# A change to a kernel

A Trainium2 kernel in raw Bass. Each change is traced through the code before it is run; then its result is given, and at the end why.

## The inputs

From the reference program:

~~~python
kernel_name = 'mk_metaformer_d1_conv_nchw256_59b277'
_drawn_inputs = setup_inputs
def setup_inputs(seed: int = 0):
    np.random.seed(seed)
    _w = jnp.asarray
    def _rec_inputs():
        import jax
        import jax.numpy as jnp
        _gk = jax.random.key(seed)
        x = -0.000929 + 1 * jax.random.normal(jax.random.fold_in(_gk, 1), (4, 256, 32, 32), jnp.float32)
        return x
    x = _rec_inputs()
    def _L0_conv_setup():
        import jax, jax.numpy as jnp
        import numpy as np
        RATE_NUM = 8
        MAX_RATE = 256
        C = 256
        key = jax.random.key(seed)
        k1, k2, k3, k4 = jax.random.split(key, 4)
        B, H, W = (4, 32, 32)
        x = jax.random.normal(k1, (B, MAX_RATE, H, W), dtype=jnp.float32)
        indexes = jax.random.randint(k2, (B * H * W,), 0, RATE_NUM, dtype=jnp.int64)
        std = np.sqrt(1.0 / 3.0) / np.sqrt(C)
        weight = jax.random.normal(k3, (RATE_NUM, MAX_RATE, C), dtype=jnp.float32) * std
        bound = 1.0 / np.sqrt(RATE_NUM)
        bias = jax.random.uniform(k4, (RATE_NUM, C), dtype=jnp.float32, minval=-bound, maxval=bound)
        return {'x': x, 'indexes': indexes, 'weight': weight, 'bias': bias}
    _L0_conv_all = _L0_conv_setup()
    _L0_conv_in = {k: v for k, v in _L0_conv_all.items() if k in ('indexes', 'weight', 'bias', )}
    del _L0_conv_all
    def _L0_ffn_setup():
        import jax, jax.numpy as jnp
        import numpy as np
        D_MODEL = 256
        N_EXPERTS = 16
        HIDDEN = 512
        SCALE = 0.02
        key = jax.random.key(seed)
        ks = jax.random.split(key, 5)
        x = jax.random.normal(ks[0], (4, 8192, D_MODEL), dtype=jnp.float32)
        gate_w = jax.random.normal(ks[1], (D_MODEL, N_EXPERTS), dtype=jnp.float32) * SCALE
        gate_b = jnp.zeros((N_EXPERTS,), dtype=jnp.float32)
        w1 = jax.random.normal(ks[2], (N_EXPERTS, D_MODEL, HIDDEN), dtype=jnp.float32) * SCALE
        w2 = jax.random.normal(ks[3], (N_EXPERTS, D_MODEL, HIDDEN), dtype=jnp.float32) * SCALE
        w3 = jax.random.normal(ks[4], (N_EXPERTS, HIDDEN, D_MODEL), dtype=jnp.float32) * SCALE
        return {'x': x, 'gate_w': gate_w, 'gate_b': gate_b, 'w1': w1, 'w2': w2, 'w3': w3}
    _L0_ffn_all = _L0_ffn_setup()
    _L0_ffn_in = {k: v for k, v in _L0_ffn_all.items() if k in ('gate_w', 'gate_b', 'w1', 'w2', 'w3', )}
    del _L0_ffn_all
    return {
        "x": x,
        "L0_conv_indexes": _L0_conv_in["indexes"],
        "L0_conv_weight": _L0_conv_in["weight"],
        "L0_conv_bias": _L0_conv_in["bias"],
        "L0_ffn_gate_w": _L0_ffn_in["gate_w"],
        "L0_ffn_gate_b": _L0_ffn_in["gate_b"],
        "L0_ffn_w1": _L0_ffn_in["w1"],
        "L0_ffn_w2": _L0_ffn_in["w2"],
        "L0_ffn_w3": _L0_ffn_in["w3"],
    }
def setup_inputs(seed=0):
    import zlib
    import numpy as np
    out = dict(_drawn_inputs(seed))
    spreads = {'L0_ffn_gate_b': (0.0, 0.8)}
    factors = {'L0_ffn_gate_w': 4.275, 'L0_ffn_w1': 3.938, 'L0_ffn_w2': 3.893, 'L0_ffn_w3': 3.893}
    for name, (base, spread) in spreads.items():
        noise = np.random.default_rng([zlib.crc32(name.encode()), seed]).standard_normal(out[name].shape)
        drawn = base * np.exp(spread * noise) if base else spread * noise
        out[name] = jnp.asarray(drawn.astype(out[name].dtype))
    for name, factor in factors.items():
        out[name] = (out[name] * factor).astype(out[name].dtype)
    return out
~~~

## The kernel

This version passes the check below. Parts that the changes do not touch are left out, as marked.

~~~python
from contextlib import ExitStack
import concourse.bass as bass
from concourse import mybir
F32 = mybir.dt.float32
I32 = mybir.dt.int32
U32 = mybir.dt.uint32
ALU = mybir.AluOpType
ACT = mybir.ActivationFunctionType
AX = mybir.AxisListType
P = 128
B, C, L = 4, 256, 1024
TOK = B * L
R = 8
E, HID = 16, 512
CC = C // P
HC = HID // P
TA = TOK // P
SB = (TOK - R) // P + R
SE = (2 * TOK - E) // P + E
CAP = TOK + P
ROW = C + 4
RING = 2
WE = 2 * CC * HID + HC * C
INVALID = 1.0e6
EPS_C, EPS_T = 1e-6, 1e-5
class Step:
    def __init__(self, n, h, p):
        self.n, self.h, self.p = n, h, p
def need(eng, sem, value):
    if isinstance(value, int) and value <= 0:
        return
    eng.wait_ge(sem, value)
def pipeline(eng, steps, unroll, lead, lag, body):
    def iteration(base, u):
        def at(k):
            d, p = divmod(u - k, unroll)
            if isinstance(base, int):
                n = base * unroll + u - k
                return Step(n, base + d, p) if 0 <= n < steps else None
            return Step(base * unroll + (u - k), base + d, p)
        body(at)
    first = -(-lag // unroll) + 1
    last = (steps - lead) // unroll
    for i in range(-lead, first * unroll):
        iteration(i // unroll, i % unroll)
    if last > first:
        with eng.Fori(first, last) as h:
            for u in range(unroll):
                iteration(h, u)
    for i in range(max(last, first) * unroll, steps + lag):
        iteration(i // unroll, i % unroll)
def metaformer_layer(nc, x, indexes, conv_w, conv_b, gate_w, gate_b, w1, w2, w3, out):
    with ExitStack() as ctx:
        def sb(name, shape, dt=F32):
            return ctx.enter_context(nc.sbuf_tensor(name, shape, dt))
        def psum(name, shape):
            return ctx.enter_context(nc.psum_tensor(name, shape, F32))
        def sem(name):
            return ctx.enter_context(nc.semaphore(name))
        def scratch(name, rows, cols):
            return nc.dram_tensor(name, (rows, cols), F32, kind="Internal").ap()
# ... lines 62 to 65 left out
        ident = sb("ident", [P, P])
        before = sb("before", [P, P])
        ones = sb("ones", [P, P])
# ... lines 69 to 76 left out
        eps_c = sb("eps_c", [P, 1])
        eps_t = sb("eps_t", [P, 1])
        cw = sb("cw", [P, CC, R, C])
        cb = sb("cb", [1, R, C])
        gw = sb("gw", [P, CC, E])
        gb = sb("gb", [P, E])
        ring = sb("ring", [P, RING, WE])
        idx_i = sb("idx_i", [TA, P], I32)
        idx_f = sb("idx_f", [TA, P])
        idx_t = sb("idx_t", [P, TA, 1])
# ... lines 87 to 106 left out
        c_cmp = sb("c_cmp", [P, SB, R])
        c_sel = sb("c_sel", [P, SB])
        c_sel_i = sb("c_sel_i", [P, SB], I32)
        x_in = sb("x_in", [P, 4, CC, P])
        a_row = sb("a_row", [P, 8, ROW])
        a_pi = sb("a_pi", [P, 8, 1], I32)
        a_st = sb("a_st", [P, 8, 6])
        a_mv = sb("a_mv", [P, 8, 2])
        a_sd = sb("a_sd", [P, 8, 1])
        b_row = sb("b_row", [P, 4, ROW])
# ... lines 117 to 140 left out
        e_t2 = sb("e_t2", [P, E], I32)
        e_tf = sb("e_tf", [P, E])
        e_inc = sb("e_inc", [P, E])
        e_inc_i = sb("e_inc_i", [P, E], I32)
        e_cmp = sb("e_cmp", [P, SE, E])
        e_cmt = sb("e_cmt", [P, SE, E])
        e_of = sb("e_of", [P, SE])
        e_clip = sb("e_clip", [P, SE])
        e_st = sb("e_st", [P, SE])
        e_j = sb("e_j", [P, SE])
        e_real = sb("e_real", [P, SE])
        e_j2 = sb("e_j2", [P, SE])
        e_adr = sb("e_adr", [P, SE])
        e_ad2 = sb("e_ad2", [P, SE])
        e_clip_i = sb("e_clip_i", [P, SE], I32)
        e_slot_i = sb("e_slot_i", [P, SE], I32)
        e_adr_i = sb("e_adr_i", [P, SE], I32)
        f_row = sb("f_row", [P, 4, ROW])
        f_k1 = sb("f_k1", [P, 4, 1])
        f_sg = sb("f_sg", [P, 4, 1])
        f_ds = sb("f_ds", [P, 4, 1])
        f_di = sb("f_di", [P, 4, 1], I32)
        f_th = sb("f_th", [P, 4, 1])
        f_g = sb("f_g", [P, 4, 1])
        f_xT = sb("f_xT", [P, 2, C])
        f_sil = sb("f_sil", [P, 2, HID])
        f_hid = sb("f_hid", [P, 2, HID])
        f_hT = sb("f_hT", [P, 2, HID])
        f_y = sb("f_y", [P, 4, C])
        t_tok = sb("t_tok", [P, TA, C])
        o_y1 = sb("o_y1", [P, 4, C])
        o_y2 = sb("o_y2", [P, 4, C])
        o_s = sb("o_s", [P, 4, C])
        o_r = sb("o_r", [P, 4, C])
        o_T = cw[:, 0].rearrange("p r n -> p (r n)").rearrange("p (b c t l) -> p b c t l", b=2, c=CC, t=4)
        ps_x = [psum(f"ps_x{i}", [P, 512]) for i in range(2)]
        ps_c = [psum(f"ps_c{i}", [P, 512]) for i in range(2)]
# ... lines 178 to 180 left out
        ps_h1, ps_h2, ps_hT = ps_t[0], ps_t[1], ps_g
# ... lines 182 to 184 left out
        cw_in, gw_in = sem("cw_in"), sem("gw_in")
# ... lines 186 to 205 left out
        totals, et = sem("totals"), sem("et")
        pads_known, table_known = sem("pads_known"), sem("table_known")
        pads_sent = sem("pads_sent")
        w_in = [sem(f"w_in{i}") for i in range(RING)]
        w_ready = sem("w_ready")
        f_in = [sem(f"f_in{i}") for i in range(4)]
        f_kd, f_sgd, f_dsd, f_did = sem("f_kd"), sem("f_sgd"), sem("f_dsd"), sem("f_did")
        f_thd, f_gd = sem("f_thd"), sem("f_gd")
        f_xtr, f_xcp, f_h1d, f_h2d = sem("f_xtr"), sem("f_xcp"), sem("f_h1d"), sem("f_h2d")
        f_sild, f_hidd, f_htr, f_hcp = sem("f_sild"), sem("f_hidd"), sem("f_htr"), sem("f_hcp")
        f_ymm, f_yd = sem("f_ymm"), sem("f_yd")
        f_sent = [sem(f"f_sent{i}") for i in range(4)]
        t_back = sem("t_back")
# ... lines 219 to 221 left out
        def value(eng, n):
            return n if isinstance(n, int) else nc.snap(n, engines=[eng.engine])
        def own_wait(eng):
            eng.wait_ge(consts, 1)
        x_v = x.rearrange("b (c p) h w -> b p c (h w)", p=P)
        out_v = out.rearrange("b (c p) h w -> b p c (h w)", p=P)
        w1_ring = ring[:, :, 0:CC * HID].rearrange("p s (c n) -> p s c n", c=CC)
        w2_ring = ring[:, :, CC * HID:2 * CC * HID].rearrange("p s (c n) -> p s c n", c=CC)
        w3_ring = ring[:, :, 2 * CC * HID:WE].rearrange("p s (c n) -> p s c n", c=HC)
        w1_v = w1.rearrange("e (c p) n -> e p c n", p=P)
        w2_v = w2.rearrange("e (c p) n -> e p c n", p=P)
        w3_v = w3.rearrange("e (c p) n -> e p c n", p=P)
        block = ctx.enter_context(nc.Block())
        @block.sync
        def _(sp):
            sp.dma_start(idx_i[:], indexes.rearrange("(t p) -> t p", p=P)).then_inc(idx_in, 16)
            def load_x(b, t, n, h):
                if not isinstance(n, int) or n >= 4:
                    need(sp, a_tr, n - 3)
                sp.dma_start(x_in[:, t % 4], x_v[b, :, :, t * P:(t + 1) * P]).then_inc(x_ready[t % 4], 16)
            for t in range(4):
                load_x(0, t, t, 0)
            for c in range(CC):
                sp.dma_start(cw[:, c], conv_w[:, c * P:(c + 1) * P, :].rearrange("r p n -> p r n")).then_inc(cw_in, 16)
            sp.dma_start(cb[:], conv_b.rearrange("(a r) n -> a r n", a=1)).then_inc(cw_in, 16)
            sp.dma_start(gw[:], gate_w.rearrange("(c p) e -> p c e", p=P)).then_inc(gw_in, 16)
            sp.dma_start(gb[:], gate_b.rearrange("(a e) -> a e", a=1).to_broadcast([P, E])).then_inc(gw_in, 16)
            sp.wait_ge(consts, 1)
# ... lines 250 to 258 left out
            with sp.Fori(1, B) as b:
                for t in range(8):
                    load_x(b, t, b * 8 + t, b * 2 + t // 4)
            def load_expert(e, slot):
                sp.dma_start(w1_ring[:, slot], w1_v[e]).then_inc(w_in[slot], 16)
                sp.dma_start(w2_ring[:, slot], w2_v[e]).then_inc(w_in[slot], 16)
                sp.dma_start(w3_ring[:, slot], w3_v[e]).then_inc(w_in[slot], 16)
            for e in range(RING):
                load_expert(e, e)
            for i in range(8):
                sp.wait_ge(a_sent[i], 16 * (TA // 8))
            def conv_rows_in(at):
                j = at(-3)
                if j:
                    need(sp, b_tsum, j.n - 3)
                    need(sp, b_took, j.n - 3)
                    sp.dma_start(b_row[:, j.p], conv_rows[bass.ds(j.n * P, P), :]).then_inc(b_in[j.p], 16)
                j = at(0)
                if j:
                    need(sp, b_tsum, j.n + 1)
                    sp.dma_start(t_rows[bass.ds(j.n * P, P), :], b_t[:, j.p]).then_inc(t_out[j.p], 16)
            pipeline(sp, SB, 4, 3, 0, conv_rows_in)
            for e in range(RING):
                sp.wait_ge(w_in[e], 48)
                sp.sem_inc(w_ready, 1)
            sp.wait_ge(table_known, 1)
            with sp.Fori(1, E // RING) as q:
                for u in range(RING):
                    last = sp.value_load(e_inc_i[0:1, bass.ds(q * RING + (u - RING), 1)], min_val=1, max_val=SE)
                    sp.wait_ge(f_ymm, last)
                    load_expert(bass.ds(q * RING + u, 1), u)
                    sp.wait_ge(w_in[u], q * 48 + 48)
                    sp.sem_inc(w_ready, 1)
            for i in range(4):
                sp.wait_ge(f_sent[i], 16 * ((SE + 3 - i) // 4))
            def y_in(at):
                j = at(-3)
                if j:
                    need(sp, o_rd, j.n - 3)
                    sp.dma_start(o_y1[:, j.p], y_rows[bass.ds(j.n * P, P), :]).then_inc(o_in[j.p], 16)
                    sp.dma_start(o_y2[:, j.p], y_rows[bass.ds(j.n * P + TOK, P), :]).then_inc(o_in[j.p], 16)
            pipeline(sp, TA, 4, 3, 0, y_in)
        @block.gpsimd
        def _(pool):
# ... lines 303 to 329 left out
            def scatter_conv(at):
                j = at(2)
                if j:
                    done = value(pool, j.n + 1)
                    own_wait(pool)
                    pool.wait_ge(a_copied, done)
                    pool.wait_ge(a_meta, done)
                    pool.indirect_dma_start(
                        out=conv_rows,
                        out_offset=bass.IndirectOffsetOnAxis(ap=a_pi[:, j.p], axis=0),
                        in_=a_row[:, j.p], in_offset=None).then_inc(a_sent[j.p], 16)
# ... lines 341 to 357 left out
            for e in range(E + 1):
                pool.indirect_dma_start(
                    out=ffn_rows, out_offset=bass.IndirectOffsetOnAxis(ap=e_pad[:, e:e + 1], axis=0),
                    in_=pad_row[:], in_offset=None).then_inc(pads_sent, 16)
            for i in range(4):
                pool.wait_ge(t_out[i], 16 * ((SB + 3 - i) // 4))
            def scatter_y(at):
                j = at(1)
                if j:
                    done = value(pool, j.n + 1)
                    own_wait(pool)
                    pool.wait_ge(f_did, done)
                    pool.wait_ge(f_yd, done)
                    pool.indirect_dma_start(
                        out=y_rows, out_offset=bass.IndirectOffsetOnAxis(ap=f_di[:, j.p], axis=0),
                        in_=f_y[:, j.p], in_offset=None, bounds_check=2 * TOK - 1,
                        oob_is_err=False).then_inc(f_sent[j.p], 16)
            for t in range(TA):
                pool.indirect_dma_start(
                    out=t_tok[:, t], out_offset=None, in_=t_rows,
                    in_offset=bass.IndirectOffsetOnAxis(ap=c_pos_i[:, t:t + 1], axis=0)).then_inc(t_back, 16)
            pipeline(pool, SE, 4, 0, 1, scatter_y)
        @block.tensor
        def _(pe):
            pe.wait_ge(consts, 18)
            pe.wait_ge(rt, 1)
            pe.transpose(ps_x[0][:, 0:TA], idx_f[:], ident[0:TA, 0:TA]).then_inc(idx_tr, 1)
            pe.wait_ge(rt, 3)
            hot = c_one[:].rearrange("p t r -> p (t r)")
            pe.matmul(ps_c[0][:, 0:TA * R], before[:], hot, start=True, stop=True)
            pe.matmul(ps_t[0][:, 0:TA * R], ones[:], hot, start=True, stop=True).then_inc(rank_c, 1)
            def transpose_x(at):
                j = at(0)
                if j:
                    pe.wait_ge(x_ready[j.p], j.h * 16 + 16)
                    need(pe, a_copied, j.n - 1)
                    for c in range(CC):
                        last = pe.transpose(ps_x[j.p % 2][:, c * P:(c + 1) * P],
                                            x_in[:, j.p, c], ident[:])
                    last.then_inc(a_tr, 1)
# ... lines 398 to 401 left out
            def conv_and_gate(at):
                j = at(0)
                if j:
                    r = pe.value_load(c_sel_i[0:1, bass.ds(j.n, 1)], min_val=0, max_val=R - 1)
                    acc = ps_c[j.p % 2][:, 0:C]
                    need(pe, b_tsum, j.n - 1)
                    pe.matmul(acc, ones[0:1, :], cb[:, bass.ds(r, 1), :].rearrange("p a n -> p (a n)"),
                              start=True, stop=False)
                    pe.wait_ge(b_xcp, j.n + 1)
                    for c in range(CC):
# ... lines 412 to 450 left out
            pe.matmul(ps_r[:, 0:E], ones[:], b_acc[:, (SB - 1) % 4], start=True,
                      stop=True).then_inc(totals, 1)
            pe.wait_ge(table_known, 1)
            pe.wait_ge(b_tsum, SB)
            def expert(at):
                j = at(-1)
                if j:
                    pe.wait_ge(f_in[j.p], j.h * 16 + 16)
                    need(pe, f_xcp, j.n - 1)
                    for c in range(CC):
                        last = pe.transpose(ps_x[j.p % 2][:, c * P:(c + 1) * P],
                                            f_row[:, j.p, c * P:(c + 1) * P], ident[:])
                    last.then_inc(f_xtr, 1)
                j = at(0)
                if j:
                    e = pe.value_load(e_clip_i[0:1, bass.ds(j.n, 1)], min_val=0, max_val=E - 1)
                    slot = pe.value_load(e_slot_i[0:1, bass.ds(j.n, 1)], min_val=0, max_val=RING - 1)
                    pe.wait_ge(w_ready, e + 1)
                    pe.wait_ge(f_xcp, j.n + 1)
                    need(pe, f_sild, j.n)
                    for c in range(CC):
                        last = pe.matmul(ps_h1[:], f_xT[:, j.p % 2, c * P:(c + 1) * P],
                                         w1_ring[:, bass.ds(slot, 1), c].rearrange("p a n -> p (a n)"),
                                         start=(c == 0), stop=(c == CC - 1))
                    last.then_inc(f_h1d, 1)
                i = at(1)
                if i:
                    pe.wait_ge(f_hidd, i.n + 1)
                    need(pe, f_hcp, i.n)
                    for c in range(HC):
                        last = pe.transpose(ps_hT[:, c * P:(c + 1) * P], f_hid[:, i.p % 2, c * P:(c + 1) * P], ident[:])
                    last.then_inc(f_htr, 1)
                if j:
                    need(pe, f_hidd, j.n)
                    for c in range(CC):
                        last = pe.matmul(ps_h2[:], f_xT[:, j.p % 2, c * P:(c + 1) * P],
                                         w2_ring[:, bass.ds(slot, 1), c].rearrange("p a n -> p (a n)"),
                                         start=(c == 0), stop=(c == CC - 1))
                    last.then_inc(f_h2d, 1)
                if i:
                    slot_i = pe.value_load(e_slot_i[0:1, bass.ds(i.n, 1)], min_val=0, max_val=RING - 1)
                    pe.wait_ge(f_hcp, i.n + 1)
                    need(pe, f_yd, i.n - 1)
                    for c in range(HC):
                        last = pe.matmul(ps_c[i.p % 2][:, 0:C], f_hT[:, i.p % 2, c * P:(c + 1) * P],
                                         w3_ring[:, bass.ds(slot_i, 1), c].rearrange("p a n -> p (a n)"),
                                         start=(c == 0), stop=(c == HC - 1))
                    last.then_inc(f_ymm, 1)
            pipeline(pe, SE, 4, 1, 1, expert)
            def transpose_out(at):
                j = at(0)
                if j:
                    pe.wait_ge(o_rd, j.n + 1)
                    need(pe, o_cp, j.n - 1)
                    for c in range(CC):
                        last = pe.transpose(ps_t[j.p % 2][:, c * P:(c + 1) * P],
                                            o_r[:, j.p, c * P:(c + 1) * P], ident[:])
                    last.then_inc(o_tr, 1)
            pipeline(pe, TA, 4, 0, 0, transpose_out)
        @block.scalar
        def _(act):
# ... lines 512 to 553 left out
                    need(act, b_rstd, j.n - 3)
                    nc.scalar.activation(b_sd[:, j.p], b_mv[:, j.p, 1:2], ACT.Sqrt, bias=eps_t[:]).then_inc(b_std, 1)
            pipeline(act, SB, 4, 1, 2, rows_b)
            act.wait_ge(table_known, 1)
            act.wait_ge(pads_sent, 16 * (E + 1))
            for i in range(4):
                act.wait_ge(b_sent[i], 32 * ((SB + 3 - i) // 4))
            def expert_act(at):
                j = at(-2)
                if j:
                    adr = act.value_load(e_adr_i[0:1, bass.ds(j.n, 1)], min_val=0, max_val=E * CAP)
                    need(act, f_xtr, j.n - 3)
                    need(act, f_did, j.n - 3)
                    need(act, f_thd, j.n - 3)
                    act.dma_start(f_row[:, j.p], ffn_rows[bass.ds(adr, P), :]).then_inc(f_in[j.p], 16)
                j = at(0)
                if j:
                    act.wait_ge(f_h1d, j.n + 1)
                    need(act, f_hidd, j.n - 1)
                    nc.scalar.activation(f_sil[:, j.p % 2], ps_h1[:], ACT.Silu).then_inc(f_sild, 1)
                    act.wait_ge(f_sgd, j.n + 1)
                    need(act, f_gd, j.n - 3)
                    nc.scalar.activation(f_th[:, j.p], f_row[:, j.p, C + 3:C + 4], ACT.Tanh,
                                         scale=f_sg[:, j.p]).then_inc(f_thd, 1)
                j = at(1)
                if j:
                    act.wait_ge(f_htr, j.n + 1)
                    need(act, f_ymm, j.n - 1)
                    nc.scalar.copy(f_hT[:, j.p % 2], ps_hT[:]).then_inc(f_hcp, 1)
            pipeline(act, SE, 4, 2, 1, expert_act)
            def out_tile(j, buf, group_before):
                act.wait_ge(o_tr, j.n + 1)
                if j.p == 0 and group_before is not None:
                    act.wait_ge(o_out[buf], group_before)
                nc.scalar.copy(o_T[:, buf, :, j.p],
                               ps_t[j.p % 2][:, 0:C].rearrange("p (c l) -> p c l", c=CC)
                               ).then_inc(o_cp, 1)
            def image(b):
                for buf in range(2):
                    for p in range(4):
                        h = b * 2 + buf
                        before_it = None if isinstance(b, int) and b == 0 else b * 16
                        out_tile(Step(h * 4 + p, h, p), buf, before_it)
                    act.wait_ge(o_cp, b * 8 + (4 * buf + 4))
                    act.dma_start(out_v[b, :, :, buf * 512:(buf + 1) * 512],
                                  o_T[:, buf].rearrange("p c t l -> p c (t l)")).then_inc(o_out[buf], 16)
# ... lines 600 to 605 left out
        def _(dve):
# ... lines 607 to 688 left out
            def rows_b(at):
# ... lines 690 to 758 left out
                if g:
                    dve.wait_ge(b_cn, g.n + 1)
                    need(dve, b_ac, g.n)
                    need(dve, b_rank, g.n - 2)
                    v.tensor_tensor(b_acc[:, g.p], b_acc[:, (g.p + 3) % 4], b_cnt[:, g.p], ALU.add).then_inc(b_ac, 1)
                if t:
                    need(dve, b_posi, t.n - 3)
                    v.tensor_copy(b_mt[:, t.p], b_row[:, t.p, C:C + 2]).then_inc(b_took, 1)
            pipeline(dve, SB, 4, 0, 3, rows_b)
            dve.wait_ge(totals, 1)
            v.tensor_copy(e_n[:, 0:E], ps_r[:, 0:E]).then_inc(et, 1)
            dve.wait_ge(et, 1)
            v.tensor_tensor(e_pad[:], e_n[:], pad_base[:], ALU.add).then_inc(pads_known, 1)
            v.tensor_scalar(e_ti[:], e_n[:, 0:E], float(P - 1), None, ALU.add).then_inc(et, 1)
            dve.wait_ge(et, 2)
            v.tensor_scalar(e_t2[:], e_ti[:], 7, None, ALU.arith_shift_right).then_inc(et, 1)
            dve.wait_ge(et, 3)
            v.tensor_scalar(e_tf[:], e_t2[:], 1.0, None, ALU.max).then_inc(et, 1)
            dve.wait_ge(et, 4)
            v.tensor_tensor_scan(e_inc[:], c_ones[:, 0:E], e_tf[:], 0.0, ALU.mult, ALU.add).then_inc(et, 1)
            dve.wait_ge(et, 5)
            v.tensor_copy(e_inc_i[:], e_inc[:]).then_inc(et, 1)
            v.tensor_tensor(e_cmp[:], e_inc[:].rearrange("p (a e) -> p a e", a=1).to_broadcast([P, SE, E]),
                            iota_s[:].rearrange("p (s a) -> p s a", a=1).to_broadcast([P, SE, E]),
                            ALU.is_le).then_inc(et, 1)
            dve.wait_ge(et, 7)
            v.tensor_reduce(e_of[:], e_cmp[:], AX.X, ALU.add).then_inc(et, 1)
            v.tensor_tensor(e_cmt[:], e_cmp[:], e_tf[:].rearrange("p (a e) -> p a e", a=1).to_broadcast([P, SE, E]),
                            ALU.mult).then_inc(et, 1)
# ... lines 788 to 794 left out
            v.tensor_tensor(e_j[:], iota_s[:], e_st[:], ALU.subtract).then_inc(et, 1)
            dve.wait_ge(et, 15)
            v.tensor_scalar(e_slot_i[:], e_clip_i[:], RING - 1, None, ALU.bitwise_and).then_inc(et, 1)
            v.tensor_tensor(e_j2[:], e_j[:], e_real[:], ALU.mult).then_inc(et, 1)
            dve.wait_ge(et, 17)
            v.scalar_tensor_tensor(out=e_adr_i[:], in0=e_j2[:], scalar=float(P), in1=e_adr[:], op0=ALU.mult,
                                   op1=ALU.add).then_inc(table_known, 1)
            def expert_dve(at):
                j = at(0)
                if j:
                    dve.wait_ge(f_in[j.p], j.h * 16 + 16)
                    need(dve, f_gd, j.n - 3)
                    v.tensor_scalar(f_k1[:, j.p], f_row[:, j.p, C + 1:C + 2], e_of[:, bass.ds(j.n, 1)], None,
                                       ALU.is_equal).then_inc(f_kd, 1)
                    dve.wait_ge(f_kd, j.n + 1)
                    v.tensor_scalar(f_sg[:, j.p], f_k1[:, j.p], 1.0, -0.5, ALU.mult, ALU.add).then_inc(f_sgd, 1)
                    v.tensor_scalar(f_ds[:, j.p], f_k1[:, j.p], -float(TOK), float(TOK), ALU.mult,
                                       ALU.add).then_inc(f_dsd, 1)
                    dve.wait_ge(f_dsd, j.n + 1)
                    if not (isinstance(j.n, int) and j.n < 4):
                        dve.wait_ge(f_sent[j.p], j.h * 16)
                    v.tensor_scalar(f_di[:, j.p], f_ds[:, j.p], f_row[:, j.p, C:C + 1], None,
                                       ALU.add).then_inc(f_did, 1)
                j = at(-1)
                if j:
                    dve.wait_ge(f_xtr, j.n + 1)
                    need(dve, f_h2d, j.n - 1)
                    v.tensor_copy(f_xT[:, j.p % 2], ps_x[j.p % 2][:, 0:C]).then_inc(f_xcp, 1)
                j = at(1)
                if j:
                    dve.wait_ge(f_thd, j.n + 1)
                    v.tensor_scalar(f_g[:, j.p], f_th[:, j.p], 0.5, 0.5, ALU.mult, ALU.add).then_inc(f_gd, 1)
                    dve.wait_ge(f_ymm, j.n + 1)
                    dve.wait_ge(f_gd, j.n + 1)
                    if not (isinstance(j.n, int) and j.n < 4):
                        dve.wait_ge(f_sent[j.p], j.h * 16)
                    v.tensor_scalar(f_y[:, j.p], ps_c[j.p % 2][:, 0:C], f_g[:, j.p], None,
                                    ALU.mult).then_inc(f_yd, 1)
                j = at(0)
                if j:
                    dve.wait_ge(f_sild, j.n + 1)
                    dve.wait_ge(f_h2d, j.n + 1)
                    need(dve, f_htr, j.n - 1)
                    v.tensor_tensor(f_hid[:, j.p % 2], f_sil[:, j.p % 2], ps_h2[:], ALU.mult).then_inc(f_hidd, 1)
            pipeline(dve, SE, 4, 1, 1, expert_dve)
            dve.wait_ge(t_back, 16 * TA)
            def add_out(at):
                j = at(0)
                if j:
                    dve.wait_ge(o_in[j.p], j.h * 32 + 32)
                    v.tensor_tensor(o_s[:, j.p], o_y1[:, j.p], o_y2[:, j.p], ALU.add).then_inc(o_sd, 1)
                    dve.wait_ge(o_sd, j.n + 1)
                    need(dve, o_tr, j.n - 3)
                    v.tensor_tensor(o_r[:, j.p], o_s[:, j.p],
                                    t_tok[:, bass.ds(j.n, 1)].rearrange("p a n -> p (a n)"),
                                    ALU.add).then_inc(o_rd, 1)
            pipeline(dve, TA, 4, 0, 0, add_out)
_INS = ["x", "L0_conv_indexes", "L0_conv_weight", "L0_conv_bias", "L0_ffn_gate_w", "L0_ffn_gate_b",
        "L0_ffn_w1", "L0_ffn_w2", "L0_ffn_w3"]
def kernel(**inputs):
# ... lines 855 to 860 left out
    for name in _INS:
        a = _np.ascontiguousarray(inputs[name])
        arrays[f"in_{name}_dram"] = a
        args.append(nc.dram_tensor(f"in_{name}_dram", a.shape, _mybir.dt.from_np(a.dtype), kind="ExternalInput").ap())
    shape = tuple(inputs["x"].shape)
    args.append(nc.dram_tensor("out_0_dram", shape, _mybir.dt.float32, kind="ExternalOutput").ap())
# ... lines 867 to 870 left out
~~~

## The check

Each version is built for the chip and then run in the instruction-level simulator with its race detector on. The run must end, and the outputs must be finite and agree with the reference within bounds. A version can fail by a data race, a semaphore race, a deadlock, NaN or inf, wrong values, a read of memory that it has not written, or a refusal by the build. The simulator fills memory that was never written with NaN and refuses most reads of bytes that still belong to an earlier tile.

## Change 1, to the kernel above

~~~diff
--- before.py
+++ after.py
@@ -2,6 +2,7 @@
 import concourse.bass as bass
 from concourse import mybir
 F32 = mybir.dt.float32
+R32 = mybir.dt.float32r
 I32 = mybir.dt.int32
 U32 = mybir.dt.uint32
 ALU = mybir.AluOpType
@@ -77,10 +78,12 @@
         eps_c = sb("eps_c", [P, 1])
         eps_t = sb("eps_t", [P, 1])
         cw = sb("cw", [P, CC, R, C])
-        cb = sb("cb", [1, R, C])
+        cb = sb("cb", [P, R, C])
         gw = sb("gw", [P, CC, E])
         gb = sb("gb", [P, E])
-        ring = sb("ring", [P, RING, WE])
+        raw = sb("raw", [P, WE])
+        ring_hi = sb("ring_hi", [P, RING, WE], R32)
+        ring_lo = sb("ring_lo", [P, RING, WE], R32)
         idx_i = sb("idx_i", [TA, P], I32)
         idx_f = sb("idx_f", [TA, P])
         idx_t = sb("idx_t", [P, TA, 1])
@@ -107,8 +110,10 @@
         c_cmp = sb("c_cmp", [P, SB, R])
         c_sel = sb("c_sel", [P, SB])
         c_sel_i = sb("c_sel_i", [P, SB], I32)
-        x_in = sb("x_in", [P, 4, CC, P])
-        a_row = sb("a_row", [P, 8, ROW])
+        t_tok = sb("t_tok", [P, TA, C])
+        t_flat = t_tok[:].rearrange("p t n -> p (t n)")
+        x_in = t_flat[:, 0:8 * C].rearrange("p (s c n) -> p s c n", s=8, c=CC)
+        a_row = t_flat[:, 8 * C:8 * C + 8 * ROW].rearrange("p (s n) -> p s n", s=8)
         a_pi = sb("a_pi", [P, 8, 1], I32)
         a_st = sb("a_st", [P, 8, 6])
         a_mv = sb("a_mv", [P, 8, 2])
@@ -141,7 +146,6 @@
         e_t2 = sb("e_t2", [P, E], I32)
         e_tf = sb("e_tf", [P, E])
         e_inc = sb("e_inc", [P, E])
-        e_inc_i = sb("e_inc_i", [P, E], I32)
         e_cmp = sb("e_cmp", [P, SE, E])
         e_cmt = sb("e_cmt", [P, SE, E])
         e_of = sb("e_of", [P, SE])
@@ -149,29 +153,33 @@
         e_st = sb("e_st", [P, SE])
         e_j = sb("e_j", [P, SE])
         e_real = sb("e_real", [P, SE])
+        e_new = sb("e_new", [P, SE])
+        e_nx = sb("e_nx", [P, SE])
+        e_nc = sb("e_nc", [P, SE])
+        e_nslot_i = sb("e_nslot_i", [P, SE], I32)
+        e_next_i = sb("e_next_i", [P, SE], I32)
         e_j2 = sb("e_j2", [P, SE])
         e_adr = sb("e_adr", [P, SE])
         e_ad2 = sb("e_ad2", [P, SE])
         e_clip_i = sb("e_clip_i", [P, SE], I32)
         e_slot_i = sb("e_slot_i", [P, SE], I32)
         e_adr_i = sb("e_adr_i", [P, SE], I32)
-        f_row = sb("f_row", [P, 4, ROW])
+        f_row = b_row
         f_k1 = sb("f_k1", [P, 4, 1])
         f_sg = sb("f_sg", [P, 4, 1])
         f_ds = sb("f_ds", [P, 4, 1])
         f_di = sb("f_di", [P, 4, 1], I32)
         f_th = sb("f_th", [P, 4, 1])
         f_g = sb("f_g", [P, 4, 1])
-        f_xT = sb("f_xT", [P, 2, C])
+        f_xhi = sb("f_xhi", [P, 2, C], R32)
+        f_xlo = sb("f_xlo", [P, 2, C], R32)
         f_sil = sb("f_sil", [P, 2, HID])
         f_hid = sb("f_hid", [P, 2, HID])
-        f_hT = sb("f_hT", [P, 2, HID])
+        f_hhi = sb("f_hhi", [P, 2, HID], R32)
+        f_hlo = sb("f_hlo", [P, 2, HID], R32)
         f_y = sb("f_y", [P, 4, C])
-        t_tok = sb("t_tok", [P, TA, C])
-        o_y1 = sb("o_y1", [P, 4, C])
-        o_y2 = sb("o_y2", [P, 4, C])
-        o_s = sb("o_s", [P, 4, C])
-        o_r = sb("o_r", [P, 4, C])
+        o_y1, o_y2 = cw[:, 1, 0:4], cw[:, 1, 4:8]
+        o_s, o_r = cb[:, 0:4], cb[:, 4:8]
         o_T = cw[:, 0].rearrange("p r n -> p (r n)").rearrange("p (b c t l) -> p b c t l", b=2, c=CC, t=4)
         ps_x = [psum(f"ps_x{i}", [P, 512]) for i in range(2)]
         ps_c = [psum(f"ps_c{i}", [P, 512]) for i in range(2)]
@@ -206,13 +214,14 @@
         totals, et = sem("totals"), sem("et")
         pads_known, table_known = sem("pads_known"), sem("table_known")
         pads_sent = sem("pads_sent")
-        w_in = [sem(f"w_in{i}") for i in range(RING)]
-        w_ready = sem("w_ready")
+        raw_in = [sem(f"raw_in{k}") for k in range(3)]
+        w_hi, w_lo = sem("w_hi"), sem("w_lo")
         f_in = [sem(f"f_in{i}") for i in range(4)]
         f_kd, f_sgd, f_dsd, f_did = sem("f_kd"), sem("f_sgd"), sem("f_dsd"), sem("f_did")
         f_thd, f_gd = sem("f_thd"), sem("f_gd")
-        f_xtr, f_xcp, f_h1d, f_h2d = sem("f_xtr"), sem("f_xcp"), sem("f_h1d"), sem("f_h2d")
-        f_sild, f_hidd, f_htr, f_hcp = sem("f_sild"), sem("f_hidd"), sem("f_htr"), sem("f_hcp")
+        f_xtr, f_xhid, f_xlod = sem("f_xtr"), sem("f_xhid"), sem("f_xlod")
+        f_h1d, f_h2d, f_sild, f_hidd = sem("f_h1d"), sem("f_h2d"), sem("f_sild"), sem("f_hidd")
+        f_htr, f_hhid, f_hlod = sem("f_htr"), sem("f_hhid"), sem("f_hlod")
         f_ymm, f_yd = sem("f_ymm"), sem("f_yd")
         f_sent = [sem(f"f_sent{i}") for i in range(4)]
         t_back = sem("t_back")
@@ -225,12 +234,24 @@
             eng.wait_ge(consts, 1)
         x_v = x.rearrange("b (c p) h w -> b p c (h w)", p=P)
         out_v = out.rearrange("b (c p) h w -> b p c (h w)", p=P)
-        w1_ring = ring[:, :, 0:CC * HID].rearrange("p s (c n) -> p s c n", c=CC)
-        w2_ring = ring[:, :, CC * HID:2 * CC * HID].rearrange("p s (c n) -> p s c n", c=CC)
-        w3_ring = ring[:, :, 2 * CC * HID:WE].rearrange("p s (c n) -> p s c n", c=HC)
-        w1_v = w1.rearrange("e (c p) n -> e p c n", p=P)
-        w2_v = w2.rearrange("e (c p) n -> e p c n", p=P)
-        w3_v = w3.rearrange("e (c p) n -> e p c n", p=P)
+        part = [(0, CC * HID), (CC * HID, 2 * CC * HID), (2 * CC * HID, WE)]
+        w_v = [w1.rearrange("e (c p) n -> e p c n", p=P), w2.rearrange("e (c p) n -> e p c n", p=P),
+               w3.rearrange("e (c p) n -> e p c n", p=P)]
+        def chunk(ring, slot, k, c):
+            width = C if k == 2 else HID
+            start = part[k][0] + c * width
+            return ring[:, bass.ds(slot, 1), start:start + width].rearrange("p a n -> p (a n)")
+        def products(pe, acc, hi, lo, slot, k, lo_stands):
+            chunks = HC if k == 2 else CC
+            for c in range(chunks):
+                x_hi = hi[:, c * P:(c + 1) * P]
+                pe.matmul(acc, x_hi, chunk(ring_hi, slot, k, c), start=(c == 0), stop=False)
+                pe.matmul(acc, x_hi, chunk(ring_lo, slot, k, c), start=False, stop=False)
+            pe.wait_ge(*lo_stands)
+            for c in range(chunks):
+                last = pe.matmul(acc, lo[:, c * P:(c + 1) * P], chunk(ring_hi, slot, k, c),
+                                 start=False, stop=(c == chunks - 1))
+            return last
         block = ctx.enter_context(nc.Block())
         @block.sync
         def _(sp):
@@ -243,7 +264,7 @@
                 load_x(0, t, t, 0)
             for c in range(CC):
                 sp.dma_start(cw[:, c], conv_w[:, c * P:(c + 1) * P, :].rearrange("r p n -> p r n")).then_inc(cw_in, 16)
-            sp.dma_start(cb[:], conv_b.rearrange("(a r) n -> a r n", a=1)).then_inc(cw_in, 16)
+            sp.dma_start(cb[0:1], conv_b.rearrange("(a r) n -> a r n", a=1)).then_inc(cw_in, 16)
             sp.dma_start(gw[:], gate_w.rearrange("(c p) e -> p c e", p=P)).then_inc(gw_in, 16)
             sp.dma_start(gb[:], gate_b.rearrange("(a e) -> a e", a=1).to_broadcast([P, E])).then_inc(gw_in, 16)
             sp.wait_ge(consts, 1)
@@ -259,12 +280,11 @@
             with sp.Fori(1, B) as b:
                 for t in range(8):
                     load_x(b, t, b * 8 + t, b * 2 + t // 4)
-            def load_expert(e, slot):
-                sp.dma_start(w1_ring[:, slot], w1_v[e]).then_inc(w_in[slot], 16)
-                sp.dma_start(w2_ring[:, slot], w2_v[e]).then_inc(w_in[slot], 16)
-                sp.dma_start(w3_ring[:, slot], w3_v[e]).then_inc(w_in[slot], 16)
-            for e in range(RING):
-                load_expert(e, e)
+            def load_expert(e):
+                for k, (lo, hi) in enumerate(part):
+                    sp.dma_start(raw[:, lo:hi].rearrange("p (c n) -> p c n", n=(C if k == 2 else HID)),
+                                 w_v[k][e]).then_inc(raw_in[k], 16)
+            load_expert(0)
             for i in range(8):
                 sp.wait_ge(a_sent[i], 16 * (TA // 8))
             def conv_rows_in(at):
@@ -278,17 +298,9 @@
                     need(sp, b_tsum, j.n + 1)
                     sp.dma_start(t_rows[bass.ds(j.n * P, P), :], b_t[:, j.p]).then_inc(t_out[j.p], 16)
             pipeline(sp, SB, 4, 3, 0, conv_rows_in)
-            for e in range(RING):
-                sp.wait_ge(w_in[e], 48)
-                sp.sem_inc(w_ready, 1)
-            sp.wait_ge(table_known, 1)
-            with sp.Fori(1, E // RING) as q:
-                for u in range(RING):
-                    last = sp.value_load(e_inc_i[0:1, bass.ds(q * RING + (u - RING), 1)], min_val=1, max_val=SE)
-                    sp.wait_ge(f_ymm, last)
-                    load_expert(bass.ds(q * RING + u, 1), u)
-                    sp.wait_ge(w_in[u], q * 48 + 48)
-                    sp.sem_inc(w_ready, 1)
+            with sp.Fori(1, E) as e:
+                sp.wait_ge(w_lo, 3 * e)
+                load_expert(e)
             for i in range(4):
                 sp.wait_ge(f_sent[i], 16 * ((SE + 3 - i) // 4))
             def y_in(at):
@@ -361,6 +373,27 @@
                     in_=pad_row[:], in_offset=None).then_inc(pads_sent, 16)
             for i in range(4):
                 pool.wait_ge(t_out[i], 16 * ((SB + 3 - i) // 4))
+            def split_lo(nxt, slot, k):
+                part_k = slice(*part[k])
+                done = value(pool, nxt * 3 + (k + 1))
+                own_wait(pool)
+                pool.wait_ge(w_hi, done)
+                pool.tensor_tensor(ring_lo[:, bass.ds(slot, 1), part_k].rearrange("p a n -> p (a n)"),
+                                   raw[:, part_k],
+                                   ring_hi[:, bass.ds(slot, 1), part_k].rearrange("p a n -> p (a n)").bitcast(F32),
+                                   ALU.subtract).then_inc(w_lo, 1)
+            def expert_pool(at):
+                j = at(0)
+                if j:
+                    nxt = pool.value_load(e_next_i[0:1, bass.ds(j.n, 1)], min_val=0, max_val=E - 1)
+                    slot = pool.value_load(e_nslot_i[0:1, bass.ds(j.n, 1)], min_val=0, max_val=RING - 1)
+                    with pool.If(nxt != 0):
+                        split_lo(nxt, slot, 0)
+                        split_lo(nxt, slot, 1)
+                scatter_y(at)
+                if j:
+                    with pool.If(nxt != 0):
+                        split_lo(nxt, slot, 2)
             def scatter_y(at):
                 j = at(1)
                 if j:
@@ -372,11 +405,12 @@
                         out=y_rows, out_offset=bass.IndirectOffsetOnAxis(ap=f_di[:, j.p], axis=0),
                         in_=f_y[:, j.p], in_offset=None, bounds_check=2 * TOK - 1,
                         oob_is_err=False).then_inc(f_sent[j.p], 16)
+            pool.wait_ge(table_known, 1)
             for t in range(TA):
                 pool.indirect_dma_start(
                     out=t_tok[:, t], out_offset=None, in_=t_rows,
                     in_offset=bass.IndirectOffsetOnAxis(ap=c_pos_i[:, t:t + 1], axis=0)).then_inc(t_back, 16)
-            pipeline(pool, SE, 4, 0, 1, scatter_y)
+            pipeline(pool, SE, 4, 0, 1, expert_pool)
         @block.tensor
         def _(pe):
             pe.wait_ge(consts, 18)
@@ -405,7 +439,7 @@
                     r = pe.value_load(c_sel_i[0:1, bass.ds(j.n, 1)], min_val=0, max_val=R - 1)
                     acc = ps_c[j.p % 2][:, 0:C]
                     need(pe, b_tsum, j.n - 1)
-                    pe.matmul(acc, ones[0:1, :], cb[:, bass.ds(r, 1), :].rearrange("p a n -> p (a n)"),
+                    pe.matmul(acc, ones[0:1, :], cb[0:1, bass.ds(r, 1), :].rearrange("p a n -> p (a n)"),
                               start=True, stop=False)
                     pe.wait_ge(b_xcp, j.n + 1)
                     for c in range(CC):
@@ -453,49 +487,43 @@
             pe.wait_ge(table_known, 1)
             pe.wait_ge(b_tsum, SB)
             def expert(at):
-                j = at(-1)
-                if j:
-                    pe.wait_ge(f_in[j.p], j.h * 16 + 16)
-                    need(pe, f_xcp, j.n - 1)
-                    for c in range(CC):
-                        last = pe.transpose(ps_x[j.p % 2][:, c * P:(c + 1) * P],
-                                            f_row[:, j.p, c * P:(c + 1) * P], ident[:])
-                    last.then_inc(f_xtr, 1)
                 j = at(0)
                 if j:
                     e = pe.value_load(e_clip_i[0:1, bass.ds(j.n, 1)], min_val=0, max_val=E - 1)
                     slot = pe.value_load(e_slot_i[0:1, bass.ds(j.n, 1)], min_val=0, max_val=RING - 1)
-                    pe.wait_ge(w_ready, e + 1)
-                    pe.wait_ge(f_xcp, j.n + 1)
+                    pe.wait_ge(w_lo, e * 3 + 1)
+                    pe.wait_ge(f_xhid, j.n + 1)
                     need(pe, f_sild, j.n)
-                    for c in range(CC):
-                        last = pe.matmul(ps_h1[:], f_xT[:, j.p % 2, c * P:(c + 1) * P],
-                                         w1_ring[:, bass.ds(slot, 1), c].rearrange("p a n -> p (a n)"),
-                                         start=(c == 0), stop=(c == CC - 1))
-                    last.then_inc(f_h1d, 1)
+                    products(pe, ps_h1[:], f_xhi[:, j.p % 2], f_xlo[:, j.p % 2], slot, 0,
+                             (f_xlod, j.n + 1)).then_inc(f_h1d, 1)
                 i = at(1)
                 if i:
                     pe.wait_ge(f_hidd, i.n + 1)
-                    need(pe, f_hcp, i.n)
+                    need(pe, f_hlod, i.n)
                     for c in range(HC):
                         last = pe.transpose(ps_hT[:, c * P:(c + 1) * P], f_hid[:, i.p % 2, c * P:(c + 1) * P], ident[:])
                     last.then_inc(f_htr, 1)
                 if j:
+                    pe.wait_ge(w_lo, e * 3 + 2)
                     need(pe, f_hidd, j.n)
+                    products(pe, ps_h2[:], f_xhi[:, j.p % 2], f_xlo[:, j.p % 2], slot, 1,
+                             (f_xlod, j.n + 1)).then_inc(f_h2d, 1)
+                k = at(-1)
+                if k:
+                    pe.wait_ge(f_in[k.p], k.h * 16 + 16)
+                    need(pe, f_xlod, k.n - 1)
                     for c in range(CC):
-                        last = pe.matmul(ps_h2[:], f_xT[:, j.p % 2, c * P:(c + 1) * P],
-                                         w2_ring[:, bass.ds(slot, 1), c].rearrange("p a n -> p (a n)"),
-                                         start=(c == 0), stop=(c == CC - 1))
-                    last.then_inc(f_h2d, 1)
+                        last = pe.transpose(ps_x[k.p % 2][:, c * P:(c + 1) * P],
+                                            f_row[:, k.p, c * P:(c + 1) * P], ident[:])
+                    last.then_inc(f_xtr, 1)
                 if i:
+                    e_i = pe.value_load(e_clip_i[0:1, bass.ds(i.n, 1)], min_val=0, max_val=E - 1)
                     slot_i = pe.value_load(e_slot_i[0:1, bass.ds(i.n, 1)], min_val=0, max_val=RING - 1)
-                    pe.wait_ge(f_hcp, i.n + 1)
+                    pe.wait_ge(w_lo, e_i * 3 + 3)
+                    pe.wait_ge(f_hhid, i.n + 1)
                     need(pe, f_yd, i.n - 1)
-                    for c in range(HC):
-                        last = pe.matmul(ps_c[i.p % 2][:, 0:C], f_hT[:, i.p % 2, c * P:(c + 1) * P],
-                                         w3_ring[:, bass.ds(slot_i, 1), c].rearrange("p a n -> p (a n)"),
-                                         start=(c == 0), stop=(c == HC - 1))
-                    last.then_inc(f_ymm, 1)
+                    products(pe, ps_c[i.p % 2][:, 0:C], f_hhi[:, i.p % 2], f_hlo[:, i.p % 2], slot_i, 2,
+                             (f_hlod, i.n + 1)).then_inc(f_ymm, 1)
             pipeline(pe, SE, 4, 1, 1, expert)
             def transpose_out(at):
                 j = at(0)
@@ -554,10 +582,19 @@
                     need(act, b_rstd, j.n - 3)
                     nc.scalar.activation(b_sd[:, j.p], b_mv[:, j.p, 1:2], ACT.Sqrt, bias=eps_t[:]).then_inc(b_std, 1)
             pipeline(act, SB, 4, 1, 2, rows_b)
+            for k in range(3):
+                act.wait_ge(raw_in[k], 16)
+                nc.scalar.copy(ring_hi[:, 0, slice(*part[k])], raw[:, slice(*part[k])]).then_inc(w_hi, 1)
             act.wait_ge(table_known, 1)
             act.wait_ge(pads_sent, 16 * (E + 1))
             for i in range(4):
                 act.wait_ge(b_sent[i], 32 * ((SB + 3 - i) // 4))
+            def split_hi(nxt, slot, k, arrived, used, step):
+                part_k = slice(*part[k])
+                act.wait_ge(raw_in[k], arrived)
+                need(act, used, step)
+                nc.scalar.copy(ring_hi[:, bass.ds(slot, 1), part_k].rearrange("p a n -> p (a n)"),
+                               raw[:, part_k]).then_inc(w_hi, 1)
             def expert_act(at):
                 j = at(-2)
                 if j:
@@ -566,20 +603,32 @@
                     need(act, f_did, j.n - 3)
                     need(act, f_thd, j.n - 3)
                     act.dma_start(f_row[:, j.p], ffn_rows[bass.ds(adr, P), :]).then_inc(f_in[j.p], 16)
-                j = at(0)
-                if j:
+                j = at(1)
+                if j:
+                    act.wait_ge(f_htr, j.n + 1)
+                    need(act, f_ymm, j.n - 1)
+                    nc.scalar.copy(f_hhi[:, j.p % 2], ps_hT[:]).then_inc(f_hhid, 1)
+                j = at(0)
+                if j:
+                    nxt = act.value_load(e_next_i[0:1, bass.ds(j.n, 1)], min_val=0, max_val=E - 1)
+                    slot = act.value_load(e_nslot_i[0:1, bass.ds(j.n, 1)], min_val=0, max_val=RING - 1)
                     act.wait_ge(f_h1d, j.n + 1)
                     need(act, f_hidd, j.n - 1)
                     nc.scalar.activation(f_sil[:, j.p % 2], ps_h1[:], ACT.Silu).then_inc(f_sild, 1)
+                i = at(-1)
+                if i:
+                    act.wait_ge(f_xtr, i.n + 1)
+                    need(act, f_h2d, i.n - 1)
+                    nc.scalar.copy(f_xhi[:, i.p % 2], ps_x[i.p % 2][:, 0:C]).then_inc(f_xhid, 1)
+                if j:
                     act.wait_ge(f_sgd, j.n + 1)
                     need(act, f_gd, j.n - 3)
                     nc.scalar.activation(f_th[:, j.p], f_row[:, j.p, C + 3:C + 4], ACT.Tanh,
                                          scale=f_sg[:, j.p]).then_inc(f_thd, 1)
-                j = at(1)
-                if j:
-                    act.wait_ge(f_htr, j.n + 1)
-                    need(act, f_ymm, j.n - 1)
-                    nc.scalar.copy(f_hT[:, j.p % 2], ps_hT[:]).then_inc(f_hcp, 1)
+                    with act.If(nxt != 0):
+                        split_hi(nxt, slot, 0, nxt * 16 + 16, f_h1d, j.n)
+                        split_hi(nxt, slot, 1, nxt * 16 + 16, f_h2d, j.n)
+                        split_hi(nxt, slot, 2, nxt * 16 + 16, f_ymm, j.n)
             pipeline(act, SE, 4, 2, 1, expert_act)
             def out_tile(j, buf, group_before):
                 act.wait_ge(o_tr, j.n + 1)
@@ -765,6 +814,10 @@
                     need(dve, b_posi, t.n - 3)
                     v.tensor_copy(b_mt[:, t.p], b_row[:, t.p, C:C + 2]).then_inc(b_took, 1)
             pipeline(dve, SB, 4, 0, 3, rows_b)
+            for k in range(3):
+                dve.wait_ge(w_hi, k + 1)
+                v.tensor_tensor(ring_lo[:, 0, slice(*part[k])], raw[:, slice(*part[k])],
+                                ring_hi[:, 0, slice(*part[k])].bitcast(F32), ALU.subtract).then_inc(w_lo, 1)
             dve.wait_ge(totals, 1)
             v.tensor_copy(e_n[:, 0:E], ps_r[:, 0:E]).then_inc(et, 1)
             dve.wait_ge(et, 1)
@@ -777,7 +830,7 @@
             dve.wait_ge(et, 4)
             v.tensor_tensor_scan(e_inc[:], c_ones[:, 0:E], e_tf[:], 0.0, ALU.mult, ALU.add).then_inc(et, 1)
             dve.wait_ge(et, 5)
-            v.tensor_copy(e_inc_i[:], e_inc[:]).then_inc(et, 1)
+            v.memset(e_new[:, 0:1], 1.0).then_inc(et, 1)
             v.tensor_tensor(e_cmp[:], e_inc[:].rearrange("p (a e) -> p a e", a=1).to_broadcast([P, SE, E]),
                             iota_s[:].rearrange("p (s a) -> p s a", a=1).to_broadcast([P, SE, E]),
                             ALU.is_le).then_inc(et, 1)
@@ -798,8 +851,23 @@
             v.tensor_tensor(e_j2[:], e_j[:], e_real[:], ALU.mult).then_inc(et, 1)
             dve.wait_ge(et, 17)
             v.scalar_tensor_tensor(out=e_adr_i[:], in0=e_j2[:], scalar=float(P), in1=e_adr[:], op0=ALU.mult,
-                                   op1=ALU.add).then_inc(table_known, 1)
+                                   op1=ALU.add)
+            v.tensor_scalar(e_nx[:], e_clip[:], 1.0, None, ALU.add).then_inc(et, 1)
+            v.tensor_tensor(e_new[:, 1:SE], e_clip[:, 1:SE], e_clip[:, 0:SE - 1], ALU.is_gt).then_inc(et, 1)
+            dve.wait_ge(et, 19)
+            v.scalar_tensor_tensor(out=e_nc[:], in0=e_nx[:], scalar=float(E), in1=e_new[:], op0=ALU.is_lt,
+                                   op1=ALU.mult).then_inc(et, 1)
+            dve.wait_ge(et, 20)
+            v.tensor_tensor(e_next_i[:], e_nc[:], e_nx[:], ALU.mult).then_inc(et, 1)
+            dve.wait_ge(et, 21)
+            v.tensor_scalar(e_nslot_i[:], e_next_i[:], RING - 1, None, ALU.bitwise_and).then_inc(table_known, 1)
             def expert_dve(at):
+                j = at(1)
+                if j:
+                    dve.wait_ge(f_hhid, j.n + 1)
+                    need(dve, f_ymm, j.n - 1)
+                    v.tensor_tensor(f_hlo[:, j.p % 2], ps_hT[:], f_hhi[:, j.p % 2].bitcast(F32),
+                                    ALU.subtract).then_inc(f_hlod, 1)
                 j = at(0)
                 if j:
                     dve.wait_ge(f_in[j.p], j.h * 16 + 16)
@@ -817,9 +885,16 @@
                                        ALU.add).then_inc(f_did, 1)
                 j = at(-1)
                 if j:
-                    dve.wait_ge(f_xtr, j.n + 1)
+                    dve.wait_ge(f_xhid, j.n + 1)
                     need(dve, f_h2d, j.n - 1)
-                    v.tensor_copy(f_xT[:, j.p % 2], ps_x[j.p % 2][:, 0:C]).then_inc(f_xcp, 1)
+                    v.tensor_tensor(f_xlo[:, j.p % 2], ps_x[j.p % 2][:, 0:C], f_xhi[:, j.p % 2].bitcast(F32),
+                                    ALU.subtract).then_inc(f_xlod, 1)
+                j = at(0)
+                if j:
+                    dve.wait_ge(f_sild, j.n + 1)
+                    dve.wait_ge(f_h2d, j.n + 1)
+                    need(dve, f_htr, j.n - 1)
+                    v.tensor_tensor(f_hid[:, j.p % 2], f_sil[:, j.p % 2], ps_h2[:], ALU.mult).then_inc(f_hidd, 1)
                 j = at(1)
                 if j:
                     dve.wait_ge(f_thd, j.n + 1)
@@ -830,12 +905,6 @@
                         dve.wait_ge(f_sent[j.p], j.h * 16)
                     v.tensor_scalar(f_y[:, j.p], ps_c[j.p % 2][:, 0:C], f_g[:, j.p], None,
                                     ALU.mult).then_inc(f_yd, 1)
-                j = at(0)
-                if j:
-                    dve.wait_ge(f_sild, j.n + 1)
-                    dve.wait_ge(f_h2d, j.n + 1)
-                    need(dve, f_htr, j.n - 1)
-                    v.tensor_tensor(f_hid[:, j.p % 2], f_sil[:, j.p % 2], ps_h2[:], ALU.mult).then_inc(f_hidd, 1)
             pipeline(dve, SE, 4, 1, 1, expert_dve)
             dve.wait_ge(t_back, 16 * TA)
             def add_out(at):
~~~

### Trace

1. The diff, hunk by hunk.
   - Adds `R32`. `cb` goes to [P, R, C]. `ring` becomes `raw` plus `ring_hi` and `ring_lo` (R32).
   - `x_in` and `a_row` become views of `t_tok`. `e_inc_i` goes; `e_new`, `e_nx`, `e_nc`, `e_nslot_i`, `e_next_i` arrive.
   - `f_row = b_row`. `f_xT` and `f_hT` become hi/lo pairs. `o_y1`, `o_y2` view `cw[:, 1]`; `o_s`, `o_r` view `cb`.
   - Semaphores: `raw_in`, `w_hi`, `w_lo`, `f_xhid`, `f_xlod`, `f_hhid`, `f_hlod` replace `w_in`, `w_ready`, `f_xcp`, `f_hcp`.
   - SP loads one expert at a time into `raw`. Pool gains `split_lo` and a `table_known` wait. PE gets `products`, and its transposes move. ACT gains `split_hi`. DVE computes expert 0's lo part, the next-expert tables, `f_xlo` and `f_hlo`, and does `f_hid` earlier.

2. Shapes. WE = 1024 + 1024 + 1024 = 3072. The view `t_flat[:, 0:8 * C]` has 2048 columns, equal to s=8 × 2 × 128; only s 0..3 are loaded. `a_row` takes 8 × 260 = 2080, ending at 4128 of 32 × 256 = 8192. `cw[:, 1, 0:4]` and `cb[:, 0:4]` are [P, 4, 256], as the old tensors were. `chunk` gives [P, 512], or [P, 256] for k = 2, starting at 2048 + 256c, ending at 3072.

3. Space. Added: ring and raw 61440 − 24576 = 36864 B, f_x 2048, f_h 4096, five e tables of 79 × 4 = 1580. Removed: `x_in` 4096, `a_row` 8320, `f_row` 4160, o buffers 16384, `e_inc_i` 64. `cb` costs nothing, since fewer partitions still reserve the bytes on all. Net growth is 11564 B. The declarations left out prevent a total; the printed large tensors come to about 150 KB before the change, against roughly 208 KiB usable in the Trainium skill. No overflow can be shown.

4. Operands. All operands of `products` are R32, and each is written under that dtype by ACT, DVE or Pool. Pool's subtraction in `split_lo` touches only `ring_lo`, `raw`, `ring_hi`, all SBUF. The DVE subtraction for `f_hlo` takes one PSUM input, `ps_hT`, which fits the one-PSUM-input limit for VectorE in the Trainium skill. Each accumulation has one `start` and one `stop`; the `wait_ge` between is harmless.

5. Tables. `et` runs to 17 as before, because the memset takes `e_inc_i`'s increment. Then `e_nx`, `e_new` give 18, 19; `e_nc` 20; `e_next_i` 21. Could `e_adr_i`, now without an increment, be unfinished at `table_known`? Two instructions follow, then waits on their completions; the Trainium skill has VectorE as a strict FIFO whose next operation starts after the pipe drains. Values: with `e_tf` at least 1 each expert owns a step. On expert e's first step `e_new` is 1 and next = e+1; for e = 15, 16 < 16 fails and next = 0. Repeated steps and the clipped tail give 0. Expert 0's first step gives 1 through the memset.

6. Raw buffer. Expert 0 is loaded; ACT waits `raw_in[k]` 16 and brings `w_hi` to 3; DVE brings `w_lo` to 3. SP at e=1 waits `w_lo` 3, so both readers of `raw` are done. ACT then waits 1 × 16 + 16 = 32. At e=15 SP waits 45 and ACT waits 256. Only one load per `raw_in[k]` is ever in flight.

7. Two engines increment `w_lo`. Can a wait be met by either? Pool's first increment follows `table_known`, which sits behind DVE's three in its queue. Pool then waits `w_hi` 4, 5, 6. The sequence is total.

8. Ring reuse. Suppose expert e begins at step n. Slot (e+1)&1 held expert e−1, last used at n−1. ACT waits `f_h1d` n, `f_h2d` n and `f_ymm` n, each meaning step n−1 is complete for that part. Pool writes the same part of `ring_lo` after `w_hi`. Does PE read the new data too soon? It waits `w_lo` at 3e+1, 3e+2, 3e+3 per part. At e=0 these are 1, 2, 3.

9. Cycle test, worst case of one tile per expert. PE iteration n: h1(n), transpose hid(n−1), h2(n), x transpose n+1, y(n−1). ACT: load of row n+2, hhi(n−1), silu(n), xhi(n+1), tanh(n), splits. DVE: hlo(n−1), routing(n), xlo(n+1), hid(n), y(n−1).
   - h1(n) needs xlo(n) from DVE iteration n−1 and weights from ACT/Pool iteration n−1.
   - hhi(n−1) needs the transpose after h1(n); hid(n−1) was finished in DVE iteration n−1.
   - xhi(n+1) needs h2(n), which needs `f_hidd` n, from iteration n−1.
   - ACT's split 2 needs y(n−1), which needs `f_hhid` n and `f_hlod` n, both earlier in iteration n, and `f_yd` n−1.
   Pool at n does splits 0 and 1, scatter(n−1), split 2. Neither ACT split waits for Pool's scatter(n−1). DVE's y(n−1) waits the scatter of n−5 and `f_di`(n) that of n−4, issued in Pool iterations n−4 and n−3. No edge turns back.
   Prologue: ACT i=−2 loads row 0; at −1 PE transposes it, ACT copies, DVE subtracts. Last: i=79 finishes step 78.

10. PSUM banks. ACT reads `ps_x` and DVE follows on `f_xhid`; PE rewrites it after `f_xlod` k−1, two steps back. `ps_hT`: ACT, then DVE on `f_hhid`, then PE on `f_hlod` i.n. `ps_h1` waits `f_sild`, `ps_h2` waits `f_hidd`, `ps_c` waits `f_yd`. The SBUF pairs: `f_xhi`/`f_xlo` wait `f_h2d` j−1, and `f_hhi`/`f_hlo` wait `f_ymm` j−1, which retires step j−2.

11. Aliases.
   - `b_row`: ACT loads `f_row` after `table_known` and all `b_sent`. DVE's last `b_took` precedes `table_known` in its queue. Parts of rows_b and scatter_ffn are left out, but `b_sent` at 32 per tile covers their DMAs. A `f_row` slot is reloaded after `f_xtr`, `f_did`, `f_thd` at j−3.
   - `t_tok`: the gathers could have overwritten `a_row`; the added Pool wait on `table_known` closes this, since SP waited every `a_sent` before reading back the rows from which that table follows.
   - `cw[:, 1]` is written after all `f_sent`, `cb` after `o_in`; the conv matmuls ended long before.

12. Removed waits. SP lost `table_known` and `f_ymm`; it no longer reads the table, and ring protection moved to ACT. The definition of `scatter_y` after `expert_pool` is resolved at call time. `3 * e` and `.bitcast` depend on builder behaviour not visible here.

13. Values. The sum hi·hi + hi·lo + lo·hi drops only lo·lo, so precision stays close to fp32; the gate still uses unchanged fp32 tensors.

14. Weighing. No race, cycle or wrong index was found. The riskiest new access is `split_hi` overwriting the expert e−1 slot, closed by `need(act, used, step)` together with PE's `w_lo` waits. Residual risk is the unseen SBUF total and builder rules on R32. The forecast is a pass.

Verdict before the run: it passes the check (chance of passing: 77 in 100).

### Result

The version passed the check.

## Why change 1 passed

A near version deadlocked:

~~~text
DeadlockException: Deadlock detected!
simulate(): machine quiescent with 14 timeline(s) still parked — deadlock:
  Core 0: DVE waits for an instruction of its own.
  The program has branches, so an instruction said to be still to come may never run.
  Core 0: DVE is stuck at I-8618 (TensorScalarPtr, kernel.py:858): et (Sem169) is 19 and must be >= 20. DVE I-8618 (TensorScalarPtr, kernel.py:858) would add 1, but DVE is stuck at it; 1 more instruction would add to it.
  Core 0: ACT is stuck at I-6018 (EventSemaphore, just before kernel.py:601): table_known (Sem171) is 0 a
~~~

From that version to this one:

~~~diff
--- before.py
+++ after.py
@@ -855,10 +855,10 @@
             v.tensor_scalar(e_nx[:], e_clip[:], 1.0, None, ALU.add).then_inc(et, 1)
             v.tensor_tensor(e_new[:, 1:SE], e_clip[:, 1:SE], e_clip[:, 0:SE - 1], ALU.is_gt).then_inc(et, 1)
-            dve.wait_ge(et, 20)
+            dve.wait_ge(et, 19)
             v.scalar_tensor_tensor(out=e_nc[:], in0=e_nx[:], scalar=float(E), in1=e_new[:], op0=ALU.is_lt,
                                    op1=ALU.mult).then_inc(et, 1)
+            dve.wait_ge(et, 20)
+            v.tensor_tensor(e_next_i[:], e_nc[:], e_nx[:], ALU.mult).then_inc(et, 1)
             dve.wait_ge(et, 21)
-            v.tensor_tensor(e_next_i[:], e_nc[:], e_nx[:], ALU.mult).then_inc(et, 1)
-            dve.wait_ge(et, 22)
             v.tensor_scalar(e_nslot_i[:], e_next_i[:], RING - 1, None, ALU.bitwise_and).then_inc(table_known, 1)
             def expert_dve(at):
~~~

The easiest place to break is DVE's hand-counted `et` chain. The change takes the `table_known` increment off `e_adr_i` and adds new links.

After `dve.wait_ge(et, 17)`, the `e_adr_i` instruction now adds nothing to `et` or `table_known`. `e_nx` and `e_new` bring `et` to 18 and 19. `dve.wait_ge(et, 19)` admits `e_nc`, which makes 20. `dve.wait_ge(et, 20)` admits `e_next_i`, which makes 21, and `dve.wait_ge(et, 21)` admits the `e_nslot_i` instruction that raises `table_known`. Each wait equals exactly the number of earlier increments.

The near version waited for 20 before `e_nc`, with only 19 increments ahead of it. Its message says this: `et` "is 19 and must be >= 20", and the stuck I-8618 "would add 1" itself. The other instruction that would add is likely `e_next_i`, behind it in the same queue. `table_known` therefore stayed 0 and ACT parked. The wait of 22 was also one too high, since `et` ends at 21; that run stopped before reaching it.

The rule comes from the code and the message: a wait cannot ask for more increments than its own queue has already issued when no other engine adds to that semaphore.

The pass shows the remaining waits hold in the simulator. It settles nothing about the chip.

The trace in hindsight. The forecast was right. Step 5 decided it: its chain 18, 19, 20, 21 is the one the near version broke. It rests in part on left-out lines for the increments between 9 and 15.

Step 9 is false in "`f_yd` n−1": for y(n−1), `need(pe, f_yd, i.n - 1)` has i.n = n−1, so the value is n−2. The weaker wait leaves its no-cycle finding standing.

Step 11 is false in saying that the gathers could have overwritten `a_row` and that the added `table_known` wait closes this. Pool's unchanged `t_out` waits already precede the gathers, and SP sends those `t_rows` writes only after waiting for every `a_sent`. The added wait stands ahead of Pool's reads of `e_next_i` and `e_nslot_i`.

Step 5's "next operation starts after the pipe drains" omits the VectorE page's exception, that an operation not held starts earlier, and its warning that the drain is not a visibility fence.

The result settles, for the checker, the space total left open in step 3 and the builder doubts of step 12 about `3 * e` and `.bitcast`.

To carry over. When a change adds or drops increments on a semaphore that one engine both raises and awaits, recount every later wait against the increments issued before it in that queue; one too many parks the engine on its own instruction.
